# Spreading the first pair's operand loads through the projection phase, later load waits in attention, and a single-instruction fill of the lambda table

A Trainium2 kernel in raw Bass, reviewed for correctness before it was run.

## The reference

~~~python
import numpy as np
import jax
import jax.numpy as jnp
def _softmax(x, axis=-1):
    return jax.nn.softmax(x, axis=axis)
def _gelu(x):
    return jax.nn.gelu(x, approximate=True)
def _silu(x):
    return jax.nn.silu(x)
def _sigmoid(x):
    return jax.nn.sigmoid(x)
def _layernorm(x, axis=-1, eps=1e-05):
    m = jnp.mean(x, axis=axis, keepdims=True)
    v = jnp.var(x, axis=axis, keepdims=True)
    return (x - m) / jnp.sqrt(v + eps)
def _scatter_add(tgt, idx, src, axis=0):
    return tgt.at[idx].add(src)
def _segment_sum(src, seg, n):
    return jax.ops.segment_sum(src, seg, n)
kernel_name = 'mk_sandwich_d2_jaxref_r4_1eff1b'
def setup_inputs(seed: int=0):
    np.random.seed(seed)
    _w = jnp.asarray
    def _L0_attn_setup():
        import math
        import jax, jax.numpy as jnp
        import numpy as np
        H = 16
        LAYER_POS = 12
        LAM_INIT = 0.8 - 0.6 * math.exp(-0.3 * (LAYER_POS - 1))
        LN_EPS = 1e-05
        def _heads(t, B, S, h, d):
            return t.reshape(B, S, h, d).transpose(0, 2, 1, 3)
        key = jax.random.key(seed)
        ks = jax.random.split(key, 12)
        B, S, E = (2, 512, 256)
        d = E // H
        w = 0.02
        return {'x': jax.random.normal(ks[0], (B, S, E), jnp.float32), 'Wq1': jax.random.normal(ks[1], (E, E), jnp.float32) * w, 'Wq2': jax.random.normal(ks[2], (E, E), jnp.float32) * w, 'Wk1': jax.random.normal(ks[3], (E, E), jnp.float32) * w, 'Wk2': jax.random.normal(ks[4], (E, E), jnp.float32) * w, 'Wv': jax.random.normal(ks[5], (E, 2 * E), jnp.float32) * w, 'Wo': jax.random.normal(ks[6], (2 * E, E), jnp.float32) * w, 'lq1': jax.random.normal(ks[7], (H, d), jnp.float32) * 0.1, 'lk1': jax.random.normal(ks[8], (H, d), jnp.float32) * 0.1, 'lq2': jax.random.normal(ks[9], (H, d), jnp.float32) * 0.1, 'lk2': jax.random.normal(ks[10], (H, d), jnp.float32) * 0.1}
    _L0_attn_in = _L0_attn_setup()
    def _L0_ffn_setup():
        import jax, jax.numpy as jnp
        import numpy as np
        EMB = 256
        FF = 4 * EMB
        def _ternary(w):
            scale = jnp.maximum(jnp.mean(jnp.abs(w)), 1e-08)
            w_t = jnp.clip(jnp.round(w / scale), -1.0, 1.0)
            return w + jax.lax.stop_gradient(w_t - w)
        key = jax.random.key(seed)
        kx, k1, k2, kb1, kb2 = jax.random.split(key, 5)
        x = jax.random.normal(kx, (4, 512, EMB), dtype=jnp.float32)
        lim1 = 1.0 / np.sqrt(EMB)
        lim2 = 1.0 / np.sqrt(FF)
        W1 = jax.random.uniform(k1, (FF, EMB), jnp.float32, -lim1, lim1)
        b1 = jax.random.uniform(kb1, (FF,), jnp.float32, -lim1, lim1)
        W2 = jax.random.uniform(k2, (EMB, FF), jnp.float32, -lim2, lim2)
        b2 = jax.random.uniform(kb2, (EMB,), jnp.float32, -lim2, lim2)
        return {'x': x, 'W1': W1, 'b1': b1, 'W2': W2, 'b2': b2}
    _L0_ffn_in = _L0_ffn_setup()
    def _L1_attn_setup():
        import jax, jax.numpy as jnp
        import numpy as np
        from jax import lax
        B, T, D = (8, 1024, 256)
        H, K = (16, 15)
        def _forward(inputs, W1, b1, W2, b2, conv_shared_weight):
            h = jnp.einsum('btd,de->bte', inputs, W1) + b1
            a, g = jnp.split(h, 2, axis=-1)
            x = a * jax.nn.sigmoid(g)
            w = jax.nn.softmax(conv_shared_weight, axis=-1)
            r = D // H
            filt = jnp.repeat(w.T.reshape(-1), r).reshape(K, D)
            filt = filt[:, None, :]
            conv = lax.conv_general_dilated(x, filt, window_strides=(1,), padding='SAME', dimension_numbers=('NHC', 'HIO', 'NHC'), feature_group_count=D)
            return jnp.einsum('btd,de->bte', conv, W2) + b2
        key = jax.random.key(seed)
        k0, k1, k2, k3 = jax.random.split(key, 4)
        scale1 = 1.0 / np.sqrt(D)
        return {'inputs': jax.random.normal(k0, (B, T, D), dtype=jnp.float32), 'W1': jax.random.normal(k1, (D, 2 * D), dtype=jnp.float32) * scale1, 'b1': jnp.zeros((2 * D,), dtype=jnp.float32), 'W2': jax.random.normal(k2, (D, D), dtype=jnp.float32) * scale1, 'b2': jnp.zeros((D,), dtype=jnp.float32), 'conv_shared_weight': jax.random.normal(k3, (H, K), dtype=jnp.float32)}
    _L1_attn_in = _L1_attn_setup()
    def _L1_ffn_setup():
        import jax, jax.numpy as jnp
        import numpy as np
        DIM = 256
        E = 16
        TOPK = 2
        G = 4
        TOPK_G = 2
        INTER = 128
        N_SHARED = 2
        ROUTE_SCALE = 1.0
        def _gate(xf, gate_w, gate_b):
            scores = xf @ gate_w.T
            scores = jax.nn.softmax(scores.astype(jnp.float32), axis=-1)
            orig = scores
            scores = scores + gate_b
            T = xf.shape[0]
            sg = scores.reshape(T, G, E // G)
            group_scores = jax.lax.top_k(sg, 2)[0].sum(-1)
            _, gidx = jax.lax.top_k(group_scores, TOPK_G)
            keep = jax.nn.one_hot(gidx, G).sum(axis=1) > 0
            sg = jnp.where(keep[:, :, None], sg, -jnp.inf)
            scores = sg.reshape(T, E)
            _, idx = jax.lax.top_k(scores, TOPK)
            weights = jnp.take_along_axis(orig, idx, axis=1)
            weights = (weights * ROUTE_SCALE).astype(xf.dtype)
            return (weights, idx)
        key = jax.random.key(seed)
        ks = jax.random.split(key, 16)
        s = lambda fan_in: 1.0 / np.sqrt(fan_in)
        inp = {'x': jax.random.normal(ks[0], (4, 256, DIM), dtype=jnp.float32), 'gate_w': jax.random.normal(ks[1], (E, DIM), dtype=jnp.float32) * s(DIM), 'gate_b': jnp.zeros((E,), dtype=jnp.float32), 'We1': jax.random.normal(ks[2], (E, DIM, INTER), dtype=jnp.float32) * s(DIM), 'be1': jnp.zeros((E, INTER), dtype=jnp.float32), 'We2': jax.random.normal(ks[3], (E, INTER, DIM), dtype=jnp.float32) * s(INTER), 'be2': jnp.zeros((E, DIM), dtype=jnp.float32), 'We3': jax.random.normal(ks[4], (E, DIM, INTER), dtype=jnp.float32) * s(DIM), 'be3': jnp.zeros((E, INTER), dtype=jnp.float32), 'ws1': jax.random.normal(ks[5], (DIM, N_SHARED * INTER), dtype=jnp.float32) * s(DIM), 'bs1': jnp.zeros((N_SHARED * INTER,), dtype=jnp.float32), 'ws2': jax.random.normal(ks[6], (N_SHARED * INTER, DIM), dtype=jnp.float32) * s(N_SHARED * INTER), 'bs2': jnp.zeros((DIM,), dtype=jnp.float32), 'ws3': jax.random.normal(ks[7], (DIM, N_SHARED * INTER), dtype=jnp.float32) * s(DIM), 'bs3': jnp.zeros((N_SHARED * INTER,), dtype=jnp.float32)}
        return inp
    _L1_ffn_in = _L1_ffn_setup()
    _d = {'L0_attn_x': _L0_attn_in['x'], 'L0_attn_Wq1': _L0_attn_in['Wq1'], 'L0_attn_Wq2': _L0_attn_in['Wq2'], 'L0_attn_Wk1': _L0_attn_in['Wk1'], 'L0_attn_Wk2': _L0_attn_in['Wk2'], 'L0_attn_Wv': _L0_attn_in['Wv'], 'L0_attn_Wo': _L0_attn_in['Wo'], 'L0_attn_lq1': _L0_attn_in['lq1'], 'L0_attn_lk1': _L0_attn_in['lk1'], 'L0_attn_lq2': _L0_attn_in['lq2'], 'L0_attn_lk2': _L0_attn_in['lk2'], 'L0_ffn_W1': _L0_ffn_in['W1'], 'L0_ffn_b1': _L0_ffn_in['b1'], 'L0_ffn_W2': _L0_ffn_in['W2'], 'L0_ffn_b2': _L0_ffn_in['b2'], 'L1_attn_W1': _L1_attn_in['W1'], 'L1_attn_b1': _L1_attn_in['b1'], 'L1_attn_W2': _L1_attn_in['W2'], 'L1_attn_b2': _L1_attn_in['b2'], 'L1_attn_conv_shared_weight': _L1_attn_in['conv_shared_weight'], 'L1_ffn_gate_w': _L1_ffn_in['gate_w'], 'L1_ffn_gate_b': _L1_ffn_in['gate_b'], 'L1_ffn_We1': _L1_ffn_in['We1'], 'L1_ffn_be1': _L1_ffn_in['be1'], 'L1_ffn_We2': _L1_ffn_in['We2'], 'L1_ffn_be2': _L1_ffn_in['be2'], 'L1_ffn_We3': _L1_ffn_in['We3'], 'L1_ffn_be3': _L1_ffn_in['be3'], 'L1_ffn_ws1': _L1_ffn_in['ws1'], 'L1_ffn_bs1': _L1_ffn_in['bs1'], 'L1_ffn_ws2': _L1_ffn_in['ws2'], 'L1_ffn_bs2': _L1_ffn_in['bs2'], 'L1_ffn_ws3': _L1_ffn_in['ws3'], 'L1_ffn_bs3': _L1_ffn_in['bs3']}
    _x0 = _d['L0_attn_x']
    _d['L0_attn_x'] = jax.random.normal(jax.random.fold_in(jax.random.key(seed), 1), (8, 1024, 256), dtype=_x0.dtype)
    del _x0
    return _d
def reference(L0_attn_x, L0_attn_Wq1, L0_attn_Wq2, L0_attn_Wk1, L0_attn_Wk2, L0_attn_Wv, L0_attn_Wo, L0_attn_lq1, L0_attn_lk1, L0_attn_lq2, L0_attn_lk2, L0_ffn_W1, L0_ffn_b1, L0_ffn_W2, L0_ffn_b2, L1_attn_W1, L1_attn_b1, L1_attn_W2, L1_attn_b2, L1_attn_conv_shared_weight, L1_ffn_gate_w, L1_ffn_gate_b, L1_ffn_We1, L1_ffn_be1, L1_ffn_We2, L1_ffn_be2, L1_ffn_We3, L1_ffn_be3, L1_ffn_ws1, L1_ffn_bs1, L1_ffn_ws2, L1_ffn_bs2, L1_ffn_ws3, L1_ffn_bs3):
    def _L0_attn_ref(x, Wq1, Wq2, Wk1, Wk2, Wv, Wo, lq1, lk1, lq2, lk2):
        import math
        import jax, jax.numpy as jnp
        import numpy as np
        H = 16
        LAYER_POS = 12
        LAM_INIT = 0.8 - 0.6 * math.exp(-0.3 * (LAYER_POS - 1))
        LN_EPS = 1e-05
        def _heads(t, B, S, h, d):
            return t.reshape(B, S, h, d).transpose(0, 2, 1, 3)
        B, S, E = x.shape
        d = E // H
        scale = 1.0 / math.sqrt(d)
        q1 = _heads(x @ Wq1, B, S, H, d)
        q2 = _heads(x @ Wq2, B, S, H, d)
        k1 = _heads(x @ Wk1, B, S, H, d)
        k2 = _heads(x @ Wk2, B, S, H, d)
        v = _heads(x @ Wv, B, S, H, 2 * d)
        causal = jnp.tril(jnp.ones((S, S), dtype=bool))
        neg_inf = jnp.float32(-jnp.inf)
        s1 = jnp.einsum('bhqd,bhkd->bhqk', q1, k1) * scale
        s2 = jnp.einsum('bhqd,bhkd->bhqk', q2, k2) * scale
        a1 = jax.nn.softmax(jnp.where(causal, s1, neg_inf), axis=-1)
        a2 = jax.nn.softmax(jnp.where(causal, s2, neg_inf), axis=-1)
        lam = jnp.exp(jnp.sum(lq1 * lk1, axis=-1)) - jnp.exp(jnp.sum(lq2 * lk2, axis=-1)) + LAM_INIT
        comb = a1 - lam[None, :, None, None] * a2
        out = jnp.einsum('bhqk,bhkv->bhqv', comb, v)
        mu = jnp.mean(out, axis=-1, keepdims=True)
        var = jnp.mean(jnp.square(out - mu), axis=-1, keepdims=True)
        normed = (out - mu) * jax.lax.rsqrt(var + LN_EPS)
        scaled = normed * (1.0 - LAM_INIT)
        merged = scaled.transpose(0, 2, 1, 3).reshape(B, S, 2 * E)
        return merged @ Wo
    def _L0_ffn_ref(x, W1, b1, W2, b2):
        import jax, jax.numpy as jnp
        import numpy as np
        EMB = 256
        FF = 4 * EMB
        def _ternary(w):
            scale = jnp.maximum(jnp.mean(jnp.abs(w)), 1e-08)
            w_t = jnp.clip(jnp.round(w / scale), -1.0, 1.0)
            return w + jax.lax.stop_gradient(w_t - w)
        h = jnp.einsum('bsd,fd->bsf', x, _ternary(W1)) + b1
        h = jax.nn.gelu(h, approximate=False)
        out = jnp.einsum('bsf,df->bsd', h, _ternary(W2)) + b2
        return out
    def _L1_attn_ref(inputs, W1, b1, W2, b2, conv_shared_weight):
        import jax, jax.numpy as jnp
        import numpy as np
        from jax import lax
        B, T, D = (8, 1024, 256)
        H, K = (16, 15)
        def _forward(inputs, W1, b1, W2, b2, conv_shared_weight):
            h = jnp.einsum('btd,de->bte', inputs, W1) + b1
            a, g = jnp.split(h, 2, axis=-1)
            x = a * jax.nn.sigmoid(g)
            w = jax.nn.softmax(conv_shared_weight, axis=-1)
            r = D // H
            filt = jnp.repeat(w.T.reshape(-1), r).reshape(K, D)
            filt = filt[:, None, :]
            conv = lax.conv_general_dilated(x, filt, window_strides=(1,), padding='SAME', dimension_numbers=('NHC', 'HIO', 'NHC'), feature_group_count=D)
            return jnp.einsum('btd,de->bte', conv, W2) + b2
        return _forward(inputs, W1, b1, W2, b2, conv_shared_weight)
    def _L1_ffn_ref(x, gate_w, gate_b, We1, be1, We2, be2, We3, be3, ws1, bs1, ws2, bs2, ws3, bs3):
        import jax, jax.numpy as jnp
        import numpy as np
        DIM = 256
        E = 16
        TOPK = 2
        G = 4
        TOPK_G = 2
        INTER = 128
        N_SHARED = 2
        ROUTE_SCALE = 1.0
        def _gate(xf, gate_w, gate_b):
            scores = xf @ gate_w.T
            scores = jax.nn.softmax(scores.astype(jnp.float32), axis=-1)
            orig = scores
            scores = scores + gate_b
            T = xf.shape[0]
            sg = scores.reshape(T, G, E // G)
            group_scores = jax.lax.top_k(sg, 2)[0].sum(-1)
            _, gidx = jax.lax.top_k(group_scores, TOPK_G)
            keep = jax.nn.one_hot(gidx, G).sum(axis=1) > 0
            sg = jnp.where(keep[:, :, None], sg, -jnp.inf)
            scores = sg.reshape(T, E)
            _, idx = jax.lax.top_k(scores, TOPK)
            weights = jnp.take_along_axis(orig, idx, axis=1)
            weights = (weights * ROUTE_SCALE).astype(xf.dtype)
            return (weights, idx)
        shape = x.shape
        xf = x.reshape(-1, DIM)
        weights, idx = _gate(xf, gate_w, gate_b)
        combine = (jax.nn.one_hot(idx, E, dtype=xf.dtype) * weights[..., None]).sum(1)
        h1 = jnp.einsum('td,edi->tei', xf, We1) + be1
        h3 = jnp.einsum('td,edi->tei', xf, We3) + be3
        h = jax.nn.silu(h1) * h3
        yo = jnp.einsum('tei,eid->ted', h, We2) + be2
        y = jnp.einsum('te,ted->td', combine, yo)
        z = jax.nn.silu(xf @ ws1 + bs1) * (xf @ ws3 + bs3) @ ws2 + bs2
        return (y + z).reshape(shape)
    x = L0_attn_x
    x = x + _layernorm(_L0_attn_ref(_layernorm(x, axis=-1), L0_attn_Wq1, L0_attn_Wq2, L0_attn_Wk1, L0_attn_Wk2, L0_attn_Wv, L0_attn_Wo, L0_attn_lq1, L0_attn_lk1, L0_attn_lq2, L0_attn_lk2), axis=-1)
    x = x + _layernorm(_L0_ffn_ref(_layernorm(x, axis=-1), L0_ffn_W1, L0_ffn_b1, L0_ffn_W2, L0_ffn_b2), axis=-1)
    x = x + _layernorm(_L1_attn_ref(_layernorm(x, axis=-1), L1_attn_W1, L1_attn_b1, L1_attn_W2, L1_attn_b2, L1_attn_conv_shared_weight), axis=-1)
    x = x + _layernorm(_L1_ffn_ref(_layernorm(x, axis=-1), L1_ffn_gate_w, L1_ffn_gate_b, L1_ffn_We1, L1_ffn_be1, L1_ffn_We2, L1_ffn_be2, L1_ffn_We3, L1_ffn_be3, L1_ffn_ws1, L1_ffn_bs1, L1_ffn_ws2, L1_ffn_bs2, L1_ffn_ws3, L1_ffn_bs3), axis=-1)
    return x
_drawn_inputs = setup_inputs
def setup_inputs(seed=0):
    import zlib
    import numpy as np
    out = dict(_drawn_inputs(seed))
    spreads = {'L1_attn_b1': (0.0, 0.1),
     'L1_attn_b2': (0.0, 0.1),
     'L1_ffn_gate_b': (0.0, 0.1),
     'L1_ffn_be1': (0.0, 0.648),
     'L1_ffn_be2': (0.0, 0.39),
     'L1_ffn_be3': (0.0, 0.676),
     'L1_ffn_bs1': (0.0, 0.1),
     'L1_ffn_bs2': (0.0, 0.1),
     'L1_ffn_bs3': (0.0, 0.1)}
    factors = {'L0_ffn_b1': 24.651, 'L0_ffn_b2': 64.0}
    for name, (base, spread) in spreads.items():
        noise = np.random.default_rng([zlib.crc32(name.encode()), seed]).standard_normal(out[name].shape)
        drawn = base * np.exp(spread * noise) if base else spread * noise
        out[name] = jnp.asarray(drawn.astype(out[name].dtype))
    for name, factor in factors.items():
        out[name] = (out[name] * factor).astype(out[name].dtype)
    return out
~~~

## The kernel before

This version passed the check below.

Parts that the change does not touch are left out, as marked.

~~~python
import math
from collections import namedtuple
from contextlib import ExitStack
import concourse.bass as bass
from concourse import mybir
F32, BF16, U32, F32R = mybir.dt.float32, mybir.dt.bfloat16, mybir.dt.uint32, mybir.dt.float32r
ALU, ACT, AX = mybir.AluOpType, mybir.ActivationFunctionType, mybir.AxisListType
P = 128
B, S, E = 8, 1024, 256
H, D = 16, 16
VD = 2 * D
VC = VD
VO = VD + 1
EC = E // P
GT = 4
GN = GT * P
G = B * S // GN
GB = S // GN
SB = S // P
MATS = 4
FF = 4 * E
FM = FF // P
K = 15
PAD = K // 2
CW = P - 2 * PAD
CNT = -(-S // CW)
ZL = 2 * P
NE, NG, INTER, NSH = 16, 4, 128, 2
NX = NE + NSH
EPG = NE // NG
TT = 2 * P
EPS = 1e-5
LAM_INIT = 0.8 - 0.6 * math.exp(-0.3 * (12 - 1))
MASKED = -1e30
BIG = 1e30
class Chain:
    def __init__(self, eng, sem, per_turn=0):
        self.eng, self.sem, self.per, self.base, self.n = eng, sem, per_turn, 0, 0
    def turn(self, g):
        assert self.n in (0, self.per), (self.n, self.per)
        self.base, self.n = g * self.per, 0
    def mark(self, ins):
        ins.then_inc(self.sem, 1)
        self.n += 1
# ... lines 45 to 74 left out
class Mem:
    def __init__(self, nc, ctx, tag):
        self.nc, self.ctx, self.tag, self.own = nc, ctx, tag, []
    def sb(self, name, shape, dt=F32):
        return self.ctx.enter_context(self.nc.sbuf_tensor(f"{self.tag}_{name}", shape, dt))
    def ps(self, name, shape=(P, 512)):
        return self.ctx.enter_context(self.nc.psum_tensor(f"{self.tag}_{name}", list(shape), F32))
    def sem(self, name):
        self.own.append(self.nc.semaphore(f"{self.tag}_{name}").__enter__())
# ... lines 84 to 94 left out
def cleared(nc, *mems):
# ... lines 96 to 113 left out
    for one in own:
        nc.release_semaphore(one)
def mean_var(v, chain, go, src, stats, mv, tiles):
    for t in range(tiles):
        chain.mark(v.bn_stats(stats[:, t, :], src(t)))
    wait_apart(v, go, chain.sem, chain.base + chain.n)
    for t in range(tiles):
        chain.mark(v.bn_aggr(mv[:, t, :], stats[:, t, :]))
    chain.wait()
def bcast(ap, shape):
    return ap.to_broadcast(shape)
def prepare(nc, ctx, I, C, total):
    t = Mem(nc, ctx, "pre")
    wload, small = t.sem("wload"), t.sem("small")
    zeroed, poolc, vec, acts, tot = (t.sem(n) for n in ("zeroed", "poolc", "vec", "acts", "tot"))
    centre, rounded, split, z_clear = (t.sem(n) for n in ("centre", "rounded", "split", "z_clear"))
    ones = t.sb("ones", [P, P])
    part = t.sb("part", [P, 2])
    thr = C["thr"]
    lqk = t.sb("lqk", [P, 4, H * D])
    lsum = t.sb("lsum", [P, 2, H])
    filt, fmax = C["filt"], t.sb("fmax", [P, H])
    wmean = t.sb("wmean", [P, EC * H])
    qkf, vf = t.sb("qkf", [P, MATS, EC, E]), t.sb("vf", [P, EC, H * VD])
    fsum = t.sb("fsum", [P, H])
    PARTS, THRESHOLDS, FILTERS = 3, 6, 24
    def load_first(sp):
        sp.dma_start(qkf[:], I["wqk"].rearrange("m (c p) n -> p m c n", p=P)).then_inc(C["s_qkv"], 16)
        sp.dma_start(vf[:], I["Wv"].rearrange("(c p) n -> p c n", p=P)).then_inc(C["s_qkv"], 16)
    def load_rest(sp):
        sp.dma_start(C["w1t"][:], I["w1t"].rearrange("(c p) n -> p c n", p=P)).then_inc(wload, 16)
        sp.dma_start(C["w2t"][:], I["w2t"].rearrange("(c p) n -> p c n", p=P)).then_inc(wload, 16)
        sp.dma_start(filt[:].rearrange("p h k -> p (h k)"), I["cw"].rearrange("h k -> (h k)").partition_broadcast(P)).then_inc(small, 16)
        for n, name in enumerate(("lq1", "lk1", "lq2", "lk2")):
            sp.dma_start(lqk[:, n, :], I[name].rearrange("h d -> (h d)").partition_broadcast(P)).then_inc(small, 16)
        sp.dma_start(C["fold"][:], I["fold"]).then_inc(small, 16)
    def constants(pool):
        pool.memset(C["ident"][:], 0.0).then_inc(zeroed, 1)
# ... lines 152 to 166 left out
    def thresholds_set(eng):
        eng.wait_ge(vec, THRESHOLDS)
    def constants_set(pe):
        pe.wait_ge(poolc, 4)
    def weights_split(pe, n):
        pe.wait_ge(split, n)
    def sum_up(pe):
        pe.wait_ge(vec, PARTS)
        nc.tensor.matmul(total[:, 0:2], ones[:], part[:], start=True, stop=True).then_inc(tot, 1)
    def round_qk(act):
        act.wait_ge(C["s_qkv"], 32)
# ... lines 178 to 181 left out
    def exponentials(act):
        act.wait_ge(vec, THRESHOLDS + 6)
        nc.scalar.activation(lsum[:], lsum[:], ACT.Exp).then_inc(acts, 1)
        nc.scalar.activation(filt[:], filt[:], ACT.Exp).then_inc(acts, 1)
    def fill_z(act, ready):
        act.wait_ge(vec, FILTERS)
        act.wait_ge(z_clear, 1)
        for k in range(K):
            act.activation(C["z"][:, :, P - 1 - k], C["filt"][:, :, k], ACT.Copy).then_inc(ready, 1)
    def vector(v):
        ch = Chain(v, vec)
        w = [C[n][:].rearrange("p c n -> p (c n)") for n in ("w1t", "w2t")]
        def begin():
            v.sem_inc(C["go"], 1)
            ch.mark(v.memset(ones[:], 1.0))
        def rest_qk():
            v.wait_ge(rounded, 1)
            v.tensor_tensor(C["wql"][:].bitcast(F32R), qkf[:], C["wqk"][:], ALU.subtract).then_inc(split, 1)
        def centred():
            wv = vf[:].rearrange("p c (h v) -> p (c h) v", h=H)
            v.tensor_reduce(wmean[:], wv, AX.X, ALU.add).then_inc(centre, 1)
            v.wait_ge(centre, 1)
            v.tensor_scalar(wmean[:], wmean[:], 1.0 / VD, None, ALU.mult).then_inc(centre, 1)
            v.wait_ge(centre, 2)
            v.tensor_tensor(wv, wv, bcast(wmean[:].unsqueeze(2), [P, EC * H, VD]), ALU.subtract).then_inc(centre, 1)
            v.wait_ge(centre, 3)
            v.wait_ge(rounded, 2)
            v.tensor_tensor(C["wvl"][:].bitcast(F32R), vf[:], C["wv"][:], ALU.subtract).then_inc(split, 1)
        def magnitude(n):
            v.wait_ge(wload, 32)
            ch.mark(v.tensor_reduce(part[:, n:n + 1], w[n], AX.X, ALU.add, apply_absolute_value=True))
        def thresholds():
            assert ch.n == PARTS
            v.wait_ge(tot, 1)
            ch.link(v.tensor_scalar(thr[:, :, 0], total[:, 0:2], 1.0 / (FF * E), 1e-8, ALU.mult, ALU.max))
            ch.link(v.tensor_scalar(thr[:, :, 1], thr[:, :, 0], -0.5, None, ALU.mult))
            ch.link(v.tensor_scalar(thr[:, :, 0], thr[:, :, 0], 0.5, None, ALU.mult))
            assert ch.n == THRESHOLDS
        def logits():
            v.wait_ge(small, 16 * 6)
            for n in range(2):
                ch.link(v.tensor_tensor(lqk[:, 2 * n, :], lqk[:, 2 * n, :], lqk[:, 2 * n + 1, :], ALU.mult))
                ch.mark(v.tensor_reduce(lsum[:, n, :], lqk[:, 2 * n, :].rearrange("p (h d) -> p h d", h=H), AX.X, ALU.add))
            ch.link(v.tensor_reduce(fmax[:], filt[:], AX.X, ALU.max))
            ch.mark(v.tensor_tensor(filt[:], filt[:], bcast(fmax[:].unsqueeze(2), [P, H, K]), ALU.subtract))
            assert ch.n == THRESHOLDS + 6
        def filters():
            v.wait_ge(acts, 2)
            ch.link(v.tensor_tensor(lsum[:, 0, :], lsum[:, 1, :], lsum[:, 0, :], ALU.subtract))
            for b in range(B):
                ch.mark(v.tensor_scalar(C["neglam"][:, b * H:(b + 1) * H], lsum[:, 0, :], -LAM_INIT, None, ALU.add))
            ch.link(v.tensor_reduce(fsum[:], filt[:], AX.X, ALU.add))
            ch.link(v.reciprocal(fsum[:], fsum[:]))
            ch.link(v.tensor_tensor(filt[:], filt[:], bcast(fsum[:].unsqueeze(2), [P, H, K]), ALU.mult))
            assert ch.n == FILTERS, ch.n
        return begin, rest_qk, centred, magnitude, thresholds, logits, filters
    return Stage(t, (load_first, load_rest), (constants, clear_z, thresholds_set), (constants_set, weights_split, sum_up),
                 (round_qk, round_v, exponentials, fill_z), vector, None)
def expert_weights(I, C):
    w = []
    for n, (we, ws) in enumerate((("We1", "ws1"), ("We3", "ws3"))):
        for c in range(EC):
            col = (n * EC + c) * INTER
# ... lines 245 to 253 left out
    w += [(C["gb"][:, t], I["gb"].partition_broadcast(P), C["s_moe"]) for t in range(GT)]
    C["n_moe"] = 16 * len(w)
    return w
def later_weights(I, C):
# ... lines 258 to 260 left out
def project(nc, ctx, I, C, pre, tp, x_in, parts, values):
    NQ = MATS * EC
    NT = G * NQ
    STATS_AT, NORM_AT, TURN_AT, REST_AT = 0, 2, 4, 6
    SUM_AT, TERN_AT = 3, 5
# ... lines 266 to 269 left out
    stats, mv, var, rstd = m.sb("stats", [P, GT, 6]), m.sb("mv", [P, GT, 2]), m.sb("var", [P, GT]), m.sb("rstd", [P, GT])
    pt = m.sb("pt", [P, NQ, 3, GN], BF16)
    rest = m.sb("rest", [P, 4, GN])
    vs = m.sb("vs", [P, 2, H, GT, VC])
    TQ = 4
    TW = EC * FF // TQ
# ... lines 276 to 278 left out
    vp = [m.ps(f"v{i}") for i in range(2)]
    x_loaded, part_stored, v_stored = m.sems("x_loaded", 2), m.sems("part_stored", NQ), m.sems("v_stored", 2)
    z_ready = m.sem("z_ready")
    (stat, var_ready, rstd_ready, xn_ready, tp_ready, xh_ready, xl_ready, qk_ready, qk_split, hi_ready, mid_ready,
# ... lines 283 to 288 left out
    def batch_stored(sp, b):
        for n in range(NQ):
            sp.wait_ge(part_stored[n], 16 * GB * (b + 1))
        for r in range(2):
# ... lines 293 to 296 left out
        batch_stored(eng, B - 1)
    def sync(sp, between):
        for g, more in enumerate(pre.sync):
            sp.dma_start(x[:, g], xg[g]).then_inc(x_loaded[g], 16)
            more(sp)
        for g in range(G):
            if g + 2 < G:
                sp.wait_ge(xn_ready, g + 1)
                sp.dma_start(x[:, g % 2], xg[g + 2]).then_inc(x_loaded[g % 2], 16)
            for n in range(NQ):
                sp.wait_ge(parts_ready, g * NQ + n + 1)
                sp.dma_start(pg[g // GB, g % GB, n // EC, n % EC], pt[:, n]).then_inc(part_stored[n], 16)
            sp.wait_ge(v_copied, g * GT + GT)
            sp.dma_start(vg[g // GB, g % GB], vs[:, g % 2].rearrange("p h t v -> p h (t v)")).then_inc(v_stored[g % 2], 16)
            if g == G // 2:
                sp.wait_ge(z_ready, K)
                sp.dma_start(C["spread"], C["z"][:].rearrange("p h l -> p (h l)")).then_inc(C["s_band"], 16)
                between()
        left(sp)
        sp.wait_ge(C["s_band"], 16)
    def gpsimd(pool):
        constants, clear_z, thresholds_set = pre.gpsimd
        constants(pool)
        pool.memset(vs[:, :, :, :, VC - 1:VC].rearrange("p s h t o -> p (s h t) o"), 1.0).then_inc(ones_set, 1)
        def rstd_of(g):
            pool.wait_ge(var_ready, g + 1)
            nc.gpsimd.tensor_tensor(rstd[:], var[:], C["neghalf"][:, 0:GT], ALU.pow).then_inc(rstd_ready, 1)
        def ternary(n, q):
            w, exact = (C[k][:].rearrange("p c n -> p (c n)")[:, q * TW:(q + 1) * TW] for k in (("w1t", "w1r"), ("w2t", "w2r"))[n])
            done = Chain(pool, tern_steps)
            done.n = 5 * (n * TQ + q)
            done.link(pool.tensor_scalar(neg[:], w, C["thr"][:, n, 1:2], None, ALU.is_lt))
            done.link(pool.tensor_scalar(wt[:], w, C["thr"][:, n, 0:1], None, ALU.is_gt))
            done.link(pool.tensor_tensor(wt[:], wt[:], neg[:], ALU.subtract))
            done.link(pool.tensor_tensor(wt[:], wt[:], w, ALU.subtract))
# ... lines 332 to 341 left out
    def vector(v):
        st = Chain(v, stat, 2 * GT)
        def statistics(g):
            st.turn(g)
            v.wait_ge(x_loaded[g % 2], 16 * (g // 2 + 1))
            mean_var(v, st, C["go"], lambda t: x[:, g % 2, t], stats, mv, GT)
            v.tensor_scalar(var[:], mv[:, :, 1], EPS, None, ALU.add).then_inc(var_ready, 1)
        def norm(g):
            v.wait_ge(rstd_ready, g + 1)
# ... lines 351 to 359 left out
        def rest_of(k):
            v.wait_ge(hi_ready, k + 1)
            if k >= 4:
                v.wait_ge(parts_ready, k - 3)
            v.tensor_tensor(rest[:, k % 4], qk[k % 4][:], pt[:, k % NQ, 0], ALU.subtract).then_inc(qk_split, 1)
        def low_of(k):
            v.wait_ge(mid_ready, k + 1)
            v.tensor_tensor(pt[:, k % NQ, 2], rest[:, k % 4], pt[:, k % NQ, 1], ALU.subtract).then_inc(parts_ready, 1)
        begin, rest_qk, centred, magnitude, thresholds, logits, filters = pre.vector(v)
        begin()
# ... lines 370 to 391 left out
    def scalar(act):
# ... lines 393 to 400 left out
        def high_of(k):
            act.wait_ge(qk_ready, k + 1)
            if k >= NQ:
                act.wait_ge(part_stored[k % NQ], 16 * (k // NQ))
            act.activation(pt[:, k % NQ, 0], qk[k % 4][:], ACT.Copy).then_inc(hi_ready, 1)
        def mid_of(k):
            act.wait_ge(qk_split, k + 1)
            act.activation(pt[:, k % NQ, 1], rest[:, k % 4], ACT.Copy).then_inc(mid_ready, 1)
        def values_of(g, t):
            if t == 0 and g >= 2:
# ... lines 411 to 480 left out
def attend(nc, keep, first, I, C, parts, values, heads):
    PARTS6 = [(0, 0), (0, 1), (1, 0), (1, 1), (0, 2), (2, 0)]
    KR = len(PARTS6) * D
    SL = 4
    T = B * H // 2
    HB = GN // P
    SCALE = 1.0 / math.sqrt(D)
    VR = VC - 1
    R, NB, NS = 6, 4, 3
    GROUPS = [(half, j, max(0, j - HB * half) * P) for half in (1, 0) for j in range(HB * (half + 1))]
    NGR = len(GROUPS)
    BLOCKS = [(a, mp) for a in range(2) for mp in range(2)]
    NST = NGR * len(BLOCKS)
    DIAG = [g for g, (half, j, off) in enumerate(GROUPS) if j >= HB * half]
    SUMS = [HB * 2, NGR]
# ... lines 496 to 500 left out
    ITEMS = [(a, item) for a in range(2) for item in items(a)]
    NI = len(ITEMS)
    NM = 4 * SB
    RING = [("max", n) for n in range(NI)]
    for before, step in ((2, ("rows", 0)), (3, ("turn", 1)), (27, ("turn", 0))):
        RING.insert(before, step)
    RING_AT = [23, 24, 27, 27, 29, 29, 29, 31, 32, 34, 34, 34, 34, 36, 37, 37, 39, 42, 42, 45, 46, 46, 48, 49,
               51, 51, 53, 54, 55, 55, 58, 59, 60, 61, 62, 63, 66, 66, 67, 67, 68]
    PV_AT = [9, 16, 21, 24, 30, 34, 36, 37, 40, 43, 50, 53]
    COPY_AT = [37, 54]
    SCALE_AT, PARTS_AT = 2, 3
# ... lines 512 to 515 left out
    RING_NO = {}
# ... lines 517 to 519 left out
    for t in range(-1, T + 1):
        for k in range(len(RING)):
            if ring_step(t, k):
                RING_NO.setdefault(ring_step(t, k), len(RING_NO))
    with ExitStack() as ctx:
        m, last = Mem(nc, ctx, "att"), Mem(nc, keep, "att")
# ... lines 526 to 530 left out
        orms = last.sb("orms", [P, 2, HB])
        ops_more = m.sb("ops_more", [KR + 3, SL - 1, 2, MATS, S], BF16)
        va_more = m.sb("va_more", [P, SL - 1, 2, SB, VC])
        ops, va = ([one[:]] + [more[:, s] for s in range(SL - 1)] for one, more in zip(first[:2], (ops_more, va_more)))
        mcol, mneg, mpart = first[2:]
        pr = m.sb("p", [P, R, 4, GN])
# ... lines 537 to 539 left out
        op = m.ps("pv")
        loaded, max_placed, o_stored = m.sems("loaded", SL), m.sems("max_placed", SL), m.sems("o_stored", 2)
        (ones_set, ring_ready, ring_read, max_joined, mp_steps, mp_ready, st_ready, exp_done, masked, pv_done, o_copied,
         norm_steps, joined, summed, scaled, head_ready) = (m.sem(n) for n in (
             "ones_set", "ring_ready", "ring_read", "max_joined", "mp_steps", "mp_ready", "st_ready", "exp_done", "masked",
             "pv_done", "o_copied", "norm_steps", "joined", "summed", "scaled", "head_ready"))
        pd = parts.rearrange("k m (t a d) n -> t k d a m n", d=D, a=2)
        vd = values.rearrange("(t a) p n -> t p a n", a=2)
        hd = heads.rearrange("(b c) p (s h n) -> b h p c s n", c=GB, s=GT, h=H // 2)
        LOADS = 16 * (2 * len(PARTS6) * 2 + 1)
        PLACED = 16 * 6
        def store(sp, t):
            q = t % 2
            sp.wait_ge(head_ready, 2 * (t + 1))
            for c in range(GB):
                sp.dma_start(hd[t // (H // 2), t % (H // 2), :, c], ofin[:, q, c * GT:(c + 1) * GT].rearrange("p s a v -> p s (a v)")).then_inc(o_stored[q], 16)
        def batch_stored(sp, b):
            for r in range(2):
                sp.wait_ge(o_stored[r], 16 * GB * (H // 4) * (b + 1))
        def load(sp, t, s):
            for n, (a, b) in enumerate(PARTS6):
                for side, part in ((0, a), (2, b)):
                    for mat in range(side, side + 2):
                        sp.dma_start(ops[s][n * D:(n + 1) * D, :, mat, :], pd[t, part, :, :, mat]).then_inc(loaded[s], 16)
            sp.dma_start(va[s].rearrange("p a t v -> p a (t v)"), vd[t]).then_inc(loaded[s], 16)
        def sync(sp):
            def place(t, s):
                sp.wait_ge(mp_ready, t + 1)
                for k in range(3):
                    for a in range(2):
                        sp.dma_start(ops[s][KR + k:KR + k + 1, a, 0:2, :], mpart[a * NM // 2:(a + 1) * NM // 2, k, :]).then_inc(max_placed[s], 16)
            later = later_weights(I, C)
            for t in range(1, 3):
                load(sp, t, t)
            sp.wait_ge(ones_set, 1)
            place(0, 0)
            for t in range(T):
                if t >= 3:
                    store(sp, t - 3)
                if t + 3 < T:
                    if t:
                        sp.wait_ge(pv_done, t * NGR)
                    load(sp, t + 3, (t + 3) % SL)
                if t == 0:
                    sp.wait_ge(ones_set, 2)
                if t + 1 < T:
                    place(t + 1, (t + 1) % SL)
                if t < SL:
                    for dst, src, sem in later[t::SL]:
                        sp.dma_start(dst, src).then_inc(sem, 16)
        def tensor(pe):
            def in_tiles(out, stationary, moving, start=True, stop=True):
                for row in range(0, P, VC):
                    ins = nc.tensor.matmul(out[row:row + VC], stationary[:, row:row + VC], moving, start=start, stop=stop, tile_position=(0, row))
                return ins
            def up_to(keys, row, w):
                return bass.AP(keys.tensor, keys.offset, (keys.ap[0], (w // 2 - P + VC + row, 2), (1, w // 2)))
            def max_item(t, n):
                a, item = ITEMS[n]
                k, s = RING_NO["max", t, n], t % SL
                if k >= NB:
                    pe.wait_ge(ring_read, k - NB + 1)
                for x, (mp, i, c) in enumerate(item):
                    w, diag = min(GN, (i + 1) * P - c * GN), i // HB == c
                    out, of, keys = ring[k % NB][:, x * w:(x + 1) * w], ops[s][0:KR, a, mp, i * P:(i + 1) * P], ops[s][0:KR, a, 2 + mp, c * GN:c * GN + w]
                    if diag and w > P:
                        for row in range(0, P, VC):
                            nc.tensor.matmul(out[row:row + VC], of[:, row:row + VC], up_to(keys, row, w), start=True, stop=False, tile_position=(0, row))
                        for row in range(0, P, VC):
                            ins = nc.tensor.matmul(out[row:row + VC, w - VC:w], C["identb"][:, row:row + VC], C["mask"][:, row:row + VC],
                                                   start=False, stop=True, tile_position=(0, row))
                        continue
                    ins = in_tiles(out, of, keys, stop=not diag)
# ... lines 613 to 627 left out
            def scores(t, n):
                (half, j, off), (a, mp), s = GROUPS[n // 4], BLOCKS[n % 4], t % SL
                if t * NST + n >= NS:
                    pe.wait_ge(exp_done, t * NST + n - NS + 1)
                in_tiles(stp[(t * NST + n) % NS][:, off:GN], ops[s][:, a, 2 + mp, j * P:(j + 1) * P],
                         ops[s][:, a, mp, half * GN + off:(half + 1) * GN]).then_inc(st_ready, 1)
            def pv(t, g):
                half, j, off = GROUPS[g]
                if j == 0 and (t or not half):
                    pe.wait_ge(o_copied, 2 * t + 1 - half)
                pe.wait_ge(exp_done, t * NST + 4 * g + 4)
                if g in DIAG:
                    pe.wait_ge(masked, t * len(DIAG) + DIAG.index(g) + 1)
                for b, (a, mp) in enumerate(BLOCKS):
                    row = b * VC
                    ins = nc.tensor.matmul(op[row:row + VC, off:GN], va[t % SL][:, a, j, :], pr[:, g % R, b, off:GN],
                                           start=(j == 0), stop=(j == HB * (half + 1) - 1), tile_position=(0, row))
                ins.then_inc(pv_done, 1)
            pe.wait_ge(loaded[0], LOADS)
            for n in range(NI):
                max_item(0, n)
            max_rows(0)
            for t in range(-1, T + 1):
                if 0 <= t < T:
                    pe.wait_ge(max_placed[t % SL], PLACED * (t // SL + 1))
                if t + 2 < T:
                    pe.wait_ge(loaded[(t + 2) % SL], LOADS * ((t + 2) // SL + 1))
                for n in range(NST):
                    if 0 <= t < T:
                        scores(t, n)
                    for late in (1, 0):
                        for g in range(NGR):
                            if PV_AT[g] == late * NST + n and 0 <= t - late < T:
                                pv(t - late, g)
                    for late in (1, 0):
                        for k in range(len(RING)):
                            if RING_AT[k] == late * NST + n and t >= late - 1 and ring_step(t - late, k):
                                kind, pair, x = ring_step(t - late, k)
                                if kind == "max":
# ... lines 667 to 669 left out
                                else:
                                    turn_sums(pair, x)
            pe.wait_ge(ring_read, len(RING_NO))
        def scalar(act):
            def copy_o(t, x):
# ... lines 675 to 678 left out
            for t in range(T + 1):
                for n in range(NST):
# ... lines 681 to 687 left out
                    for x in range(2):
                        late, at_ = divmod(COPY_AT[x], NST)
                        if n == at_ and 0 <= t - late < T:
                            copy_o(t - late, x)
        def gpsimd(pool, between):
            done = Chain(pool, summed)
            steps, mc = Chain(pool, scaled), Chain(pool, mp_steps, 3)
            def max_parts(t):
                mc.turn(t)
                pool.wait_ge(ring_read, RING_NO["rows", t, 0] + 1)
                if t:
                    pool.wait_ge(max_placed[(t - 1) % SL], PLACED * ((t - 1) // SL + 1))
                mc.link(pool.tensor_copy(mpart[:, 0], mneg[:, 0]))
                mc.link(pool.tensor_tensor(mneg[:, 1], mneg[:, 0], mpart[:, 0], ALU.subtract))
# ... lines 702 to 752 left out
        def vector(v):
# ... lines 754 to 774 left out
            def max_row(t):
                k = RING_NO["rows", t, 0]
                v.wait_ge(ring_ready, k + 1)
                if t:
                    v.wait_ge(mp_ready, t)
                v.tensor_scalar(mneg[:, 0], ring[k % NB][0:NM, 0:P], -1.0, None, ALU.mult).then_inc(ring_read, 1)
            def norm(t, x):
                k, no = 2 * t + x, RING_NO["turn", t, x]
# ... lines 783 to 789 left out
                nch.link(v.reciprocal(rl[:], o[:, :, :, VR]))
                lam = C["neglam"][:, 2 * t:2 * t + 2]
                nch.link(v.tensor_tensor(rl[:, :, 1:4:2], rl[:, :, 1:4:2], bcast(lam.unsqueeze(1), [P, HB, 2]), ALU.mult))
                v.tensor_tensor(o12[:, k % 2], o[:, :, :, 0:VR], bcast(rl[:].unsqueeze(3), [P, HB, 4, VR]), ALU.mult).then_inc(ring_read, 1)
            for n in range(NI):
                reduce_item(0, n)
            max_row(0)
            for t in range(-1, T + 1):
                for k in range(len(RING)):
                    if ring_step(t, k):
                        kind, pair, x = ring_step(t, k)
                        if kind == "max":
                            reduce_item(pair, x)
                        elif kind == "rows":
                            max_row(pair)
                        else:
                            norm(pair, x)
        def load_first(sp):
            load(sp, 0, 0)
        def set_first(pool):
            pool.memset(ops[0][KR:KR + 3, :, 2:4, :].rearrange("p a m n -> p a (m n)"), 1.0).then_inc(ones_set, 1)
        return Stage(m, sync, gpsimd, tensor, scalar, vector, (load_first, set_first, store, batch_stored, T))
class Power:
    def __init__(self, C, before, asked, told):
        self.asked, self.told, self.C, self.before = asked, told, C, before
    def request(self, ins):
        ins.then_inc(self.asked, 1)
    def receive(self, v, k):
        v.wait_ge(self.told, self.before + k + 1)
    def ask(self, v, ins, k):
        self.request(ins)
# ... lines 821 to 829 left out
def turn_order():
    HC = H * VD // P
    order = [(g, c) for g in range(2) for c in range(HC)] + [(0, HC + c) for c in range(EC)]
    for g in range(G):
        order += [(g + 2, c) for c in range(HC) if g + 2 < G] + [(g + 1, HC + c) for c in range(EC) if g + 1 < G]
    before = {one: n for n, one in enumerate(order)}
    last = {}
    for n, (g, c) in enumerate(order):
        last[g, c] = max([k for k in range(n) if order[k][1] % 2 == c % 2], default=None)
    return order, before, last
def merge_and_ffn(nc, ctx, early, I, C, heads, x_in, x_out, batch_stored):
    HC = H * VD // P
    NTP = HC + EC
# ... lines 843 to 867 left out
    def load_x(sp, g):
        sp.dma_start(xs[:, g % 2], at(xg, g)).then_inc(x_loaded[g % 2], 16)
    def load_first(sp):
        for g in range(2):
            load_heads(sp, g)
# ... lines 873 to 1038 left out
    def vector(v, conv_part):
# ... lines 1040 to 1064 left out
        def finish_stats(g):
            if g:
                v.wait_ge(yf_ready, g)
            for n in range(2):
                v.wait_ge(yo_ready, g * GT + 2 * n + 2)
                v.tensor_tensor(yb[:, 2 * n:2 * n + 2], yo[n][:].rearrange("p (t e) -> p t e", t=2),
                                bcast(C["b2"][:].unsqueeze(1), [P, 2, E]), ALU.add).then_inc(yo_read, 1)
            v.wait_ge(yo_read, 2 * g + 2)
            spread(2, lambda t: yb[:, t])
# ... lines 1074 to 1109 left out
        return lambda: finish_stats(G - 1), lambda: scales(2, nth["c", G - 1], y_scale), lambda: finish(G - 1)
    return Stage(m, sync, gpsimd, tensor, scalar, vector, (load_first, load_next, (tp, ya, hp, yo), merged, rows_stored))
def project_attend_ffn_conv(nc, I, C, parts, values, heads, x_in, x_mid, x_out):
    FIRST, LAST = 2, len(power_order()) - 2
    with ExitStack() as ctx:
# ... lines 1115 to 1123 left out
        with ExitStack() as until_project:
# ... lines 1125 to 1132 left out
            prj = project(nc, until_project, I, C, pre, tp, x_in, parts, values)
        parts_stored, left = prj.more
        e = Mem(nc, ctx, "ffn")
        early = e.sb("os", [P, 2, GT, H * VD]), e.sb("xs", [P, 2, GT, E])
        att = attend(nc, ctx, first, I, C, parts, values, heads)
        load_pair, set_ones, store_heads, batch_stored, pairs = att.more
        ffn = merge_and_ffn(nc, ctx, early, I, C, heads, x_in, x_mid, batch_stored)
        load_first, load_next, banks, merged, rows_stored = ffn.more
        cnv = convolve(nc, ctx, I, C, x_mid, x_out, low, merge_ends, banks, merged, rows_stored)
        ctx.callback(cleared, nc, pre.mem, prj.mem, att.mem, ffn.mem, cnv.mem)
        block = ctx.enter_context(nc.Block())
        @block.sync
        def _(sp):
            def first_pair():
                parts_stored(sp, 0)
                load_pair(sp)
            prj.sync(sp, first_pair)
            att.sync(sp)
            load_first(sp)
            store_heads(sp, pairs - 3)
            store_heads(sp, pairs - 2)
            load_next(sp, 2)
            store_heads(sp, pairs - 1)
            load_next(sp, 3)
            conv_loads, conv_rest = cnv.sync(sp)
            ffn.sync(sp, conv_loads)
            conv_rest()
        @block.gpsimd
        def _(pool):
# ... lines 1162 to 1166 left out
            cnv.gpsimd(pool, 0, 1)
            ffn.gpsimd(pool, LAST, len(power_order()))
            cnv.gpsimd(pool, 1, 2 * B)
        @block.tensor
# ... lines 1171 to 1205 left out
def convolve(nc, ctx, I, C, x_in, x_out, low, merge_ends, banks, merged, rows_stored):
    XC = CNT * CW + 2 * PAD
    XB = 4
    HC = P // D
    GROUPS = [(c, s) for c in range(EC) for s in ((0, 3), (3, 6), (6, HC))]
    NGR = len(GROUPS)
    TP = CNT // 3
# ... lines 1213 to 1233 left out
    NPAD = 2 * EC * 2 + 4
# ... lines 1235 to 1240 left out
    def sync(sp):
        def load(b):
            for g in range(2 * b, 2 * b + 2):
                rows_stored(sp, g)
# ... lines 1245 to 1447 left out
    def vector(v):
# ... lines 1449 to 1480 left out
        def add_bias(b, n):
# ... lines 1482 to 1484 left out
            v.tensor_tensor(yb[:, 2 * n:2 * n + 2], yo[n % 2][:].rearrange("p (t e) -> p t e", t=2),
                            bcast(cb2[:].unsqueeze(1), [P, 2, E]), ALU.add).then_inc(yo_read, 1)
        def finish(b, h):
            half = slice(h * GT, (h + 1) * GT)
# ... lines 1489 to 1491 left out
        def ffn_part(g, n):
# ... lines 1493 to 1501 left out
            if g == G - 2 and n == FM - 1:
# ... lines 1503 to 1509 left out
                v.wait_ge(bias_steps, 1)
                v.tensor_scalar(bias_t, bias_t, C["ident"][0:2, 1:2], None, ALU.mult).then_inc(bias_steps, 1)
                v.wait_ge(bias_steps, 2)
                v.wait_ge(pads, NPAD)
# ... lines 1514 to 1559 left out
def experts(nc, I, C, x_in, x_out):
    NT2 = (2 * B * S + NE * (TT - 1)) // TT
    REG = B * S + TT
    DUMP = NE * REG
    LEAST = 2 * B * S // TT
    NDUMP = NT2 - LEAST
    SPARE = DUMP - LEAST * TT
    TQ = TT // P
    XB = 4
    GW = E + XB
    RW = GW + 1
    XN, YB, XR = 4, 5, 7
    EVERY = NT2 // (XR + 1)
    W3, W2, BE2, BI = 2 * INTER, 4 * INTER, 4 * INTER + E, 4 * INTER + 2 * E
    rows = nc.dram_tensor("moe_rows", (DUMP + NDUMP * TT, RW), F32, kind="Internal").ap()
    outs = nc.dram_tensor("moe_outs", (2 * B * S + XB * TT, E), F32, kind="Internal").ap()
    with ExitStack() as ctx:
# ... lines 1577 to 1636 left out
        NC = 14
# ... lines 1638 to 1687 left out
        def _(pool):
# ... lines 1689 to 1705 left out
            def send(g):
# ... lines 1707 to 1713 left out
                for t in range(GT):
                    for k in range(2):
                        n = k * GT + t
                        pool.indirect_dma_start(out=rows[:, :], out_offset=bass.IndirectOffsetOnAxis(ap=slot[:, g, n:n + 1], axis=0),
                                                in_=xn[:, g % XN, k, t], in_offset=None).then_inc(scattered[g % XN], 16)
            for g in range(2):
                power.serve(nc, pool, var[:], rstd[:, g], g)
# ... lines 1721 to 1731 left out
            def send_back(i):
                pool.wait_ge(ids_ready, i + 1)
                pool.wait_ge(yo_ready, i + 1)
                for t in range(TQ):
                    pool.indirect_dma_start(out=outs[:, :], out_offset=bass.IndirectOffsetOnAxis(ap=ident_u[:, i % XB, t:t + 1], axis=0),
                                            in_=yo[:, i % XB, t], in_offset=None).then_inc(yo_stored[i % XB], 16)
            for i in range(2):
                ids(i)
# ... lines 1740 to 1923 left out
        def _(v):
# ... lines 1925 to 1935 left out
            def shift(g):
                v.wait_ge(lg_ready, g + 1)
                got = rt[:, 0:GT * NE].rearrange("p (t e) -> p t e", t=GT)
                own.link(v.tensor_reduce(mx[:], got, AX.X, ALU.max))
                v.tensor_tensor(lg[:], got, bcast(mx[:].unsqueeze(2), T3), ALU.subtract).then_inc(lg_shift, 1)
            s4 = sc[:].rearrange("p t (g e) -> p (t g) e", g=NG)
            s5 = sc[:].rearrange("p t (g e) -> p t g e", g=NG)
# ... lines 1943 to 1993 left out
            def keep(g):
                for n in range(2):
                    v.wait_ge(y_ready, 2 * g + n + 1)
                    v.tensor_tensor(sh[:, g, 2 * n:2 * n + 2], y[n][:].rearrange("p (t e) -> p t e", t=2),
                                    bcast(C["bs2"][:].unsqueeze(1), [P, 2, E]), ALU.add).then_inc(sh_ready, 1)
            v.wait_ge(consts, NC)
            v.wait_ge(C["s_moe"], C["n_moe"])
# ... lines 2001 to 2038 left out
            v.tensor_reduce(tab[:, 0:1], starts[:], AX.X, ALU.add).then_inc(tab_ready, 1)
            v.tensor_reduce(tab[:, 1:2], part[:], AX.X, ALU.add).then_inc(tab_ready, 1)
            v.wait_ge(tabt_ready, 1)
            v.tensor_tensor(tab_i[:, 0], tp[0][0:1, 0:NT2], dump_row[:], ALU.add).then_inc(rows_ready, 1)
# ... lines 2043 to 2059 left out
            def biased(i, one):
# ... lines 2061 to 2063 left out
                v.tensor_tensor(yo[:, i % XB], yx[i % 2][:].rearrange("p (t e) -> p t e", t=TQ),
                                bcast(part_of(one, BE2, BE2 + E).unsqueeze(1), [P, TQ, E]), ALU.add).then_inc(unweighted, 1)
                v.wait_ge(unweighted, i + 1)
                v.wait_ge(weights_kept, i + 1)
                v.tensor_tensor(yo[:, i % XB], yo[:, i % XB], bcast(gate_w[:, i % XB].unsqueeze(2), [P, TQ, E]), ALU.mult).then_inc(yo_ready, 1)
            v.wait_ge(rows_ready, 5)
            for r in range(XN):
# ... lines 2071 to 2103 left out
def program(nc, I, out):
    with ExitStack() as ctx:
        m = Mem(nc, ctx, "c")
        C = {
# ... lines 2108 to 2117 left out
        parts = nc.dram_tensor("parts", (3, MATS, B * E, S), BF16, kind="Internal").ap()
        values = nc.dram_tensor("values", (B * H, P, SB * VC), F32, kind="Internal").ap()
        heads = nc.dram_tensor("heads", (B * GB, P, GT * H * VD), F32, kind="Internal").ap()
        z_rows = nc.dram_tensor("z_rows", (P * (H * ZL + 1) + ZL,), F32, kind="Internal").ap()
        C["spread"] = z_rows[0:P * (H * ZL + 1)].rearrange("(p n) -> p n", p=P)[:, 0:H * ZL]
        C["bands"] = z_rows[P - 1:P - 1 + P * H * ZL].rearrange("(p h l) -> p h l", p=P, h=H)[:, :, 0:CW]
        x2 = nc.dram_tensor("x2", (B * S, E), F32, kind="Internal").ap()
        x3 = nc.dram_tensor("x3", (B * S, E), F32, kind="Internal").ap()
        XW = [P, NE, 2 * EC * INTER + 2 * E + 2]
# ... lines 2127 to 2156 left out
def kernel(**inputs):
# ... lines 2158 to 2162 left out
    for name, a in layouts({k: np.asarray(v) for k, v in inputs.items()}).items():
        arrays[f"in_{name}"] = np.ascontiguousarray(a)
        aps[name] = nc.dram_tensor(f"in_{name}", a.shape, mybir.dt.from_np(a.dtype), kind="ExternalInput").ap()
    out = nc.dram_tensor("out_x", (B * S, E), F32, kind="ExternalOutput").ap()
# ... lines 2167 to 2170 left out
~~~

## The change

The change shortens the hand-over from the projection phase to the attention phase. The 25 loads of the first head pair are issued one at a time between the projection's stores from group 8 on, instead of in one burst. Pair 0's maximum rows are placed before pair 2 is loaded, and TensorE waits for a pair's operands at that pair's first maximum item rather than at the top of a turn. The eight small writes of `neglam` become one broadcast instruction, with the step count adjusted.

~~~diff
--- before.py
+++ after.py
@@ -135,9 +135,9 @@
     filt, fmax = C["filt"], t.sb("fmax", [P, H])
     wmean = t.sb("wmean", [P, EC * H])
     qkf, vf = t.sb("qkf", [P, MATS, EC, E]), t.sb("vf", [P, EC, H * VD])
     fsum = t.sb("fsum", [P, H])
-    PARTS, THRESHOLDS, FILTERS = 3, 6, 24
+    PARTS, THRESHOLDS, FILTERS = 3, 6, 25 - B
     def load_first(sp):
         sp.dma_start(qkf[:], I["wqk"].rearrange("m (c p) n -> p m c n", p=P)).then_inc(C["s_qkv"], 16)
         sp.dma_start(vf[:], I["Wv"].rearrange("(c p) n -> p c n", p=P)).then_inc(C["s_qkv"], 16)
     def load_rest(sp):
@@ -227,10 +227,9 @@
             assert ch.n == THRESHOLDS + 6
         def filters():
             v.wait_ge(acts, 2)
             ch.link(v.tensor_tensor(lsum[:, 0, :], lsum[:, 1, :], lsum[:, 0, :], ALU.subtract))
-            for b in range(B):
-                ch.mark(v.tensor_scalar(C["neglam"][:, b * H:(b + 1) * H], lsum[:, 0, :], -LAM_INIT, None, ALU.add))
+            ch.mark(v.tensor_scalar(C["neglam"][:].rearrange("p (b h) -> p b h", b=B), bcast(lsum[:, 0, :].unsqueeze(1), [P, B, H]), -LAM_INIT, None, ALU.add))
             ch.link(v.tensor_reduce(fsum[:], filt[:], AX.X, ALU.add))
             ch.link(v.reciprocal(fsum[:], fsum[:]))
             ch.link(v.tensor_tensor(filt[:], filt[:], bcast(fsum[:].unsqueeze(2), [P, H, K]), ALU.mult))
             assert ch.n == FILTERS, ch.n
@@ -305,14 +304,15 @@
                 sp.dma_start(x[:, g % 2], xg[g + 2]).then_inc(x_loaded[g % 2], 16)
             for n in range(NQ):
                 sp.wait_ge(parts_ready, g * NQ + n + 1)
                 sp.dma_start(pg[g // GB, g % GB, n // EC, n % EC], pt[:, n]).then_inc(part_stored[n], 16)
+                if g >= G // 2 and n % 2:
+                    between((g - G // 2) * NQ // 2 + n // 2)
             sp.wait_ge(v_copied, g * GT + GT)
             sp.dma_start(vg[g // GB, g % GB], vs[:, g % 2].rearrange("p h t v -> p h (t v)")).then_inc(v_stored[g % 2], 16)
             if g == G // 2:
                 sp.wait_ge(z_ready, K)
                 sp.dma_start(C["spread"], C["z"][:].rearrange("p h l -> p (h l)")).then_inc(C["s_band"], 16)
-                between()
         left(sp)
         sp.wait_ge(C["s_band"], 16)
     def gpsimd(pool):
         constants, clear_z, thresholds_set = pre.gpsimd
@@ -555,25 +555,28 @@
                 sp.dma_start(hd[t // (H // 2), t % (H // 2), :, c], ofin[:, q, c * GT:(c + 1) * GT].rearrange("p s a v -> p s (a v)")).then_inc(o_stored[q], 16)
         def batch_stored(sp, b):
             for r in range(2):
                 sp.wait_ge(o_stored[r], 16 * GB * (H // 4) * (b + 1))
+        def load_one(sp, t, s, k):
+            if k < 4 * len(PARTS6):
+                n, mat = k // 4, k % 4
+                sp.dma_start(ops[s][n * D:(n + 1) * D, :, mat, :], pd[t, PARTS6[n][mat // 2], :, :, mat]).then_inc(loaded[s], 16)
+            if k == 4 * len(PARTS6):
+                sp.dma_start(va[s].rearrange("p a t v -> p a (t v)"), vd[t]).then_inc(loaded[s], 16)
         def load(sp, t, s):
-            for n, (a, b) in enumerate(PARTS6):
-                for side, part in ((0, a), (2, b)):
-                    for mat in range(side, side + 2):
-                        sp.dma_start(ops[s][n * D:(n + 1) * D, :, mat, :], pd[t, part, :, :, mat]).then_inc(loaded[s], 16)
-            sp.dma_start(va[s].rearrange("p a t v -> p a (t v)"), vd[t]).then_inc(loaded[s], 16)
+            for k in range(4 * len(PARTS6) + 1):
+                load_one(sp, t, s, k)
         def sync(sp):
             def place(t, s):
                 sp.wait_ge(mp_ready, t + 1)
                 for k in range(3):
                     for a in range(2):
                         sp.dma_start(ops[s][KR + k:KR + k + 1, a, 0:2, :], mpart[a * NM // 2:(a + 1) * NM // 2, k, :]).then_inc(max_placed[s], 16)
             later = later_weights(I, C)
-            for t in range(1, 3):
-                load(sp, t, t)
+            load(sp, 1, 1)
             sp.wait_ge(ones_set, 1)
             place(0, 0)
+            load(sp, 2, 2)
             for t in range(T):
                 if t >= 3:
                     store(sp, t - 3)
                 if t + 3 < T:
@@ -596,8 +599,10 @@
                 return bass.AP(keys.tensor, keys.offset, (keys.ap[0], (w // 2 - P + VC + row, 2), (1, w // 2)))
             def max_item(t, n):
                 a, item = ITEMS[n]
                 k, s = RING_NO["max", t, n], t % SL
+                if n == 0:
+                    pe.wait_ge(loaded[s], LOADS * (t // SL + 1))
                 if k >= NB:
                     pe.wait_ge(ring_read, k - NB + 1)
                 for x, (mp, i, c) in enumerate(item):
                     w, diag = min(GN, (i + 1) * P - c * GN), i // HB == c
@@ -642,17 +647,14 @@
                     row = b * VC
                     ins = nc.tensor.matmul(op[row:row + VC, off:GN], va[t % SL][:, a, j, :], pr[:, g % R, b, off:GN],
                                            start=(j == 0), stop=(j == HB * (half + 1) - 1), tile_position=(0, row))
                 ins.then_inc(pv_done, 1)
-            pe.wait_ge(loaded[0], LOADS)
             for n in range(NI):
                 max_item(0, n)
             max_rows(0)
             for t in range(-1, T + 1):
                 if 0 <= t < T:
                     pe.wait_ge(max_placed[t % SL], PLACED * (t // SL + 1))
-                if t + 2 < T:
-                    pe.wait_ge(loaded[(t + 2) % SL], LOADS * ((t + 2) // SL + 1))
                 for n in range(NST):
                     if 0 <= t < T:
                         scores(t, n)
                     for late in (1, 0):
@@ -803,10 +805,10 @@
                         elif kind == "rows":
                             max_row(pair)
                         else:
                             norm(pair, x)
-        def load_first(sp):
-            load(sp, 0, 0)
+        def load_first(sp, k):
+            load_one(sp, 0, 0, k)
         def set_first(pool):
             pool.memset(ops[0][KR:KR + 3, :, 2:4, :].rearrange("p a m n -> p a (m n)"), 1.0).then_inc(ones_set, 1)
         return Stage(m, sync, gpsimd, tensor, scalar, vector, (load_first, set_first, store, batch_stored, T))
 class Power:
@@ -1142,11 +1144,12 @@
         ctx.callback(cleared, nc, pre.mem, prj.mem, att.mem, ffn.mem, cnv.mem)
         block = ctx.enter_context(nc.Block())
         @block.sync
         def _(sp):
-            def first_pair():
-                parts_stored(sp, 0)
-                load_pair(sp)
+            def first_pair(k):
+                if k == 0:
+                    parts_stored(sp, 0)
+                load_pair(sp, k)
             prj.sync(sp, first_pair)
             att.sync(sp)
             load_first(sp)
             store_heads(sp, pairs - 3)
~~~

## The check

The check is the build for the chip, then a run in the instruction-level simulator with its race detector on. The run must end, and the outputs must be finite and agree with the reference within bounds. The ways it can end:

A. it passes
B. a data race: two accesses to the same memory (SBUF, PSUM or DRAM) that nothing orders, a PSUM bank conflict among them
C. a semaphore race: a wait that different increments can meet, or an increment or clear that is not ordered with a wait and can change what the wait sees
D. deadlock or hang: instructions wait on each other for ever, whether the build finds the cycle, the simulator stops, or the run times out
E. NaN or inf turns up in an output or on the way
F. wrong values: finite, but they differ from the reference by more than the check allows
G. a read of memory that was never written or still holds another tile's data, or an access out of bounds
H. the build refuses the kernel: no space, an operand or instruction that the hardware rules do not allow, or a check of the builder such as low-precision accumulation
I. the chip stops the program with an error

## The review, before the run

**Count on `vec`.** `logits` ends at THRESHOLDS + 6 = 12. `filters` now adds one link, one mark and three links, giving 17. `FILTERS = 25 - B` is 17 with B = 8, and the assert checks it at build. `fill_z` waits for the same name, and every other visible wait on `vec` (PARTS, THRESHOLDS, THRESHOLDS + 6) lies before the change.

**`neglam` shape.** The old slices `b * H:(b + 1) * H` show a [P, B*H] tile, so the view `p b h` is legal. The input is `lsum[:, 0, :]` with a zero step over b. The same broadcast form is used for `b2`. The values are unchanged. The following `ch.link` on VectorE covers the write before `norm` reads it.

**Number of loads.** NQ = 8 and G = 16. For g = 8..15 and odd n, the index `(g - G // 2) * NQ // 2 + n // 2` runs over 0..31 with each value once. `load_one` acts on k = 0..23 and on 24, and does nothing above. That is 25 DMAs of 16, or 400, and LOADS = 16 * 25. The mapping n = k // 4, mat = k % 4, `PARTS6[n][mat // 2]` gives part a for mats 0 and 1 and part b for mats 2 and 3, as the old nested loops did.

**DRAM read after write.** `parts_stored(sp, 0)` still runs before the first load (k == 0), and later loads follow on the same queue. It now runs at g = 8, n = 1. By then `parts_ready` has reached 66. `high_of` waits for `part_stored[k % NQ]` before each reuse, so every `part_stored[n]` is at least 112 against the 32 needed. Each of these semaphores has at most one store in flight, so 32 can only mean groups 0 and 1. The `v` stores for groups 0..7 have been issued, so that wait can also be met. Stores from g = 8 on belong to batch 4 and later, while pair 0 reads batch 0 rows.

**Destination of the early loads.** `ops[0]` and `va[0]` come from `first`, which is handed in from outside `attend`. The loads now start before the `z_ready` wait. If `ops[0]` shared bytes with `z`, the old version would already have raced, because it did not wait for the `spread` DMA. The allocation lines are hidden, so this rests on inference.

**Moved waits on TensorE.** Ring t computes maxima of pair t + 2, because pair 0 is done before the loop and ring -1 must handle pair 1. RING[0] is `("max", 0)` at step 23 and RING_AT never decreases, so `n == 0` is the first touch of each pair's slot. In turn t before step 23, TensorE uses pairs t - 1, t and t + 1 only. `scores` and `pv` of a pair come after its maxima, so they inherit the wait. The threshold LOADS * (t // SL + 1) cannot be met by a later round: reloading the slot waits for `pv_done` of the pair that held it.

**Ordering lost in turn 0.** The first scores no longer follow `loaded[2]`. They still follow `max_placed[0]`, from DMAs issued after `left(sp)`, so reuse of projection memory and PSUM banks stays ordered.

**Deadlock.** `place(0, 0)` now precedes `load(sp, 2, 2)`. It needs `mp_ready` 1, hence pair 0's maxima and rows, which need only `loaded[0]`. Ring -1 needs `loaded[1]`, issued before it. Rows of pair 1 come in ring 0 after two maxima of pair 2, so `place(1, 1)` needs `loaded[2]`. That load is issued before the loop that places pair 1. In steady state the load of pair t + 2 needs `pv_done` through pair t - 2, which ends in turn t - 1 at step 5, before the wait in turn t.

**Slots and ones rows.** Loads touch partitions 0..95. `place` and the ones memsets touch 96..98 on different mats, and the `ones_set` waits still precede both first placements.

The place that deserves the least trust is the earlier start of the loads into `ops[0]`, because the tile's allocation is not visible. Next is the moved wait in `max_item`, which depends on the hidden `ring_step`.

A 93%, B 2%, C 1%, D 2%, E 0.3%, F 0.7%, G 0.5%, H 0.4%, I 0.1%.

Forecast: A.

## The result

The version passed the check. It also gave the right result on a Trainium2 chip.

## Which parts matter

Each of these was run through the same check:

- the change without its part at lines 572 to 600 (from `for t in range(1, 3):`) of the kernel before: failed with a data race ("RaceCondition: Single-core race (core 0) / READ(att_ops_more) without proper synchronization with prior op WRITE(att_ops_more) that updates att_loaded1 to 48, but this READ only waited on att_loaded1 >= 0. The prior op is SDMA packets on HWDGE queue of SP (qSPDynamicHW) engines 0,1,2,3,4,5,6,7,8,9,10,11,12,13,14,15 (#198 on engine 0). / Prior Instruction I-455 :  SP DMACopy out=[dt.bfloat16@att_ops_more_set+2048:[[24576, 16], [4096, 2], [1, 1024]]] in=[dt.bfloat16@parts_set+4227072:[[1024, 16], [16384, 2], [1, 1024]]] queue=qSPDynamicHW mode=Copy oob_is_")
- the change without its part at lines 646 to 654 (from `pe.wait_ge(loaded[0], LOADS)`) of the kernel before: passed the check

## Why

**The moved wait on TensorE.** With the change complete, the only printed wait of TensorE on a pair's `loaded` count is in `max_item`: `pe.wait_ge(loaded[s], LOADS * (t // SL + 1))` when `n == 0`. It is enough because `RING[0]` is `("max", 0)`. As far as the printed lines show (`ring_step` is left out), the maximum items are therefore the first readers of a pair's slot, and that pair's `scores` and `pv` follow on the same queue.

LOADS is 16 * 25 = 400, which matches the 25 transfers that `load` issues. A slot is reloaded only after the `pv` matmuls of its last pair have ended: `sp.wait_ge(pv_done, t * NGR)` precedes `load(sp, t + 3, (t + 3) % SL)`. A later round therefore cannot fill an earlier count.

The first run with a part left out shows what this line carries. Without lines 572 to 600 the new wait is missing, while the old ones stay deleted. The checker reports a READ of `att_ops_more` that "only waited on att_loaded1 >= 0". The write it names raises `att_loaded1` to 48. That is the third transfer of pair 1, k = 2, mat 2, as the `+2048` in its output pattern also says.

The second run kept the old waits beside the new one and passed. Deleting `pe.wait_ge(loaded[0], LOADS)` and the wait at the top of a turn is thus not needed for correctness. The two deletions need a wait that replaces them, which here is the new line.

**The new order in `sync`.** `place(0, 0)` now comes before `load(sp, 2, 2)`. It waits for `mp_ready` 1. That needs pair 0's maxima and rows, which TensorE issues before its loop. Pair 1's rows come after the first maxima of pair 2, as the `insert` of `("rows", 0)` at index 2 suggests. So `load(sp, 2, 2)` must be issued before `place(1, 1)`, and it stands before the `for t in range(T)` loop. Had it been put after `place(1, 1)`, SP would wait for `mp_ready` 2 while TensorE waited for `loaded[2]` (not run). The first run also restored the old order, but its message concerns the missing wait, so the order was not tested alone.

**The spread loads of pair 0.** The index `(g - G // 2) * NQ // 2 + n // 2` takes each value 0..31 once. `load_one` acts on 0..24, so `loaded[0]` reaches exactly 400. `parts_stored(sp, 0)` still runs at k == 0, before the first read of `parts`. Groups from 8 on write batches 4 to 7, while pair 0 reads batch 0. One transfer fewer would have left TensorE waiting for ever (not run).

**The lambda table.** Eight marks became one, and `FILTERS = 25 - B` is 17: 12 after `logits`, then five steps. The line `assert ch.n == FILTERS, ch.n` would have stopped the build with the old 24. The input repeats by a zero step over b, and each output element is written once.

**What is not settled.** The race report names pair 1. Pair 0's maximum items, which TensorE issues first, were not flagged; whether its `scores` and `pv` reads would have been is not shown. No run left out the spread loads or the lambda fill. No timing is shown, so the gain is open. That the early loads into `ops[0]` do not overlap a live projection tile is supported by the passing run, not by a printed allocation.

## On a chip

The version gave the right result on a Trainium2 chip, but one right run does not show every timing of the transfers. The semaphore waits are what bear on that: the Trainium skill's "DMA: Bandwidth & Descriptors" says only the full completion count means the data has landed, and the code waits for all 400 of a pair's 25 transfers. Nothing shown tests other timings.

## The review in hindsight

The forecast was right. The deciding step was that "`n == 0` is the first touch of each pair's slot", joined with the threshold argument that a slot is reloaded only after `pv_done`. The run without the new wait failed with a read of `att_ops_more` that waited on no count of `att_loaded1`; the message as printed does not name the reading instruction. The review also worked out that `place(1, 1)` needs `loaded[2]`, which fixes where `load(sp, 2, 2)` may stand.

One argument was weaker than it looked. On the earlier loads into `ops[0]` the review said that if they shared bytes with `z`, "the old version would already have raced". That covers `z` only. It says nothing of a tile last used between the new, earlier issue point and the old one, which came after `sp.wait_ge(z_ready, K)`. The review did mark this as inference and as the least trusted place, and the passing run closed it.

It did not remark that the old waits could have stayed without harm, which the second run shows.

## What to carry to other kernels

When a wait is moved to a later point, find the first reader of the buffer on that engine and check that the new wait stands before it. Then check that nothing else relied on the old place. Deleting the old wait and adding the new one are one change: with the deletion kept and the new wait left out (the old load order was restored in the same run), the race detector reported a read that waited on a count of 0. When several transfers share a completion semaphore, wait for the sum of all of them and check that no later transfer can raise the count before all of them have completed, since the Trainium skill's "DMA: Bandwidth & Descriptors" says an intermediate value does not tell which bytes have landed.
